# A change to a kernel

A Trainium2 kernel in raw Bass for eight cores. Each change is traced through the code before it is run; then its result is given, and at the end why.

## The reference

~~~python
import numpy as np
import jax
import jax.numpy as jnp
def _softmax(x, axis=-1):
    return jax.nn.softmax(x, axis=axis)
def _gelu(x):
    return jax.nn.gelu(x, approximate=True)
def _silu(x):
    return jax.nn.silu(x)
def _sigmoid(x):
    return jax.nn.sigmoid(x)
def _layernorm(x, axis=-1, eps=1e-05):
    m = jnp.mean(x, axis=axis, keepdims=True)
    v = jnp.var(x, axis=axis, keepdims=True)
    return (x - m) / jnp.sqrt(v + eps)
def _scatter_add(tgt, idx, src, axis=0):
    return tgt.at[idx].add(src)
def _segment_sum(src, seg, n):
    return jax.ops.segment_sum(src, seg, n)
kernel_name = 'mk_adaln_d1_jaxref_r4_1bcd97'
def setup_inputs(seed: int=0):
    np.random.seed(seed)
    _w = jnp.asarray
    def _L0_attn_setup():
        import jax, jax.numpy as jnp
        import numpy as np
        B, T, K, H = (2, 512, 256, 16)
        key = jax.random.key(seed)
        ks = jax.random.split(key, 9)
        sc = 0.02
        return {'x': jax.random.normal(ks[0], (B, T, K), dtype=jnp.float32), 'Wq_w': jax.random.normal(ks[1], (K, K), dtype=jnp.float32) * sc, 'Wq_b': jax.random.normal(ks[2], (K,), dtype=jnp.float32) * sc, 'Wk_w': jax.random.normal(ks[3], (K, K), dtype=jnp.float32) * sc, 'Wk_b': jax.random.normal(ks[4], (K,), dtype=jnp.float32) * sc, 'Wv_w': jax.random.normal(ks[5], (K, K), dtype=jnp.float32) * sc, 'Wv_b': jax.random.normal(ks[6], (K,), dtype=jnp.float32) * sc, 'Wo_w': jax.random.normal(ks[7], (K, K), dtype=jnp.float32) * sc, 'Wo_b': jax.random.normal(ks[8], (K,), dtype=jnp.float32) * sc}
    _L0_attn_in = _L0_attn_setup()
    def _L0_ffn_setup():
        import jax, jax.numpy as jnp
        import numpy as np
        E = 8
        K = 2
        D = 256
        B, N = (4, 1024)
        DC = 128
        key = jax.random.key(seed)
        ks = jax.random.split(key, 6)
        x = jax.random.normal(ks[0], (B, N, D), jnp.float32)
        cond = jax.random.normal(ks[1], (B, N, DC), jnp.float32)
        mask = jnp.ones((B, N), jnp.float32)
        W_shared = jax.random.normal(ks[2], (D, D), jnp.float32) * 0.02
        W_expert = jax.random.normal(ks[3], (D, D), jnp.float32) * 0.02
        W_gate = jax.random.normal(ks[4], (D, E - 1), jnp.float32) * 0.02
        bias = jnp.zeros((D,), jnp.float32)
        return dict(x=x, cond=cond, mask=mask, W_shared=W_shared, W_expert=W_expert, W_gate=W_gate, bias=bias)
    _L0_ffn_in = _L0_ffn_setup()
    _L0_c = _w((lambda *s: np.random.randn(*s).astype(np.float32) * 0.05)(4, 256))
    _L0_wmod = _w((lambda *s: np.random.randn(*s).astype(np.float32) * 0.05)(256, 6 * 256) * 256 ** (-0.5))
    _d = {'L0_attn_x': _L0_attn_in['x'], 'L0_attn_Wq_w': _L0_attn_in['Wq_w'], 'L0_attn_Wq_b': _L0_attn_in['Wq_b'], 'L0_attn_Wk_w': _L0_attn_in['Wk_w'], 'L0_attn_Wk_b': _L0_attn_in['Wk_b'], 'L0_attn_Wv_w': _L0_attn_in['Wv_w'], 'L0_attn_Wv_b': _L0_attn_in['Wv_b'], 'L0_attn_Wo_w': _L0_attn_in['Wo_w'], 'L0_attn_Wo_b': _L0_attn_in['Wo_b'], 'L0_ffn_cond': _L0_ffn_in['cond'], 'L0_ffn_mask': _L0_ffn_in['mask'], 'L0_ffn_W_shared': _L0_ffn_in['W_shared'], 'L0_ffn_W_expert': _L0_ffn_in['W_expert'], 'L0_ffn_W_gate': _L0_ffn_in['W_gate'], 'L0_ffn_bias': _L0_ffn_in['bias'], 'L0_c': _L0_c, 'L0_wmod': _L0_wmod}
    _x0 = _d['L0_attn_x']
    _d['L0_attn_x'] = jax.random.normal(jax.random.fold_in(jax.random.key(seed), 1), (4, 1024, 256), dtype=_x0.dtype)
    del _x0
    return _d
def reference(L0_attn_x, L0_attn_Wq_w, L0_attn_Wq_b, L0_attn_Wk_w, L0_attn_Wk_b, L0_attn_Wv_w, L0_attn_Wv_b, L0_attn_Wo_w, L0_attn_Wo_b, L0_ffn_cond, L0_ffn_mask, L0_ffn_W_shared, L0_ffn_W_expert, L0_ffn_W_gate, L0_ffn_bias, L0_c, L0_wmod):
    def _L0_attn_ref(x, Wq_w, Wq_b, Wk_w, Wk_b, Wv_w, Wv_b, Wo_w, Wo_b):
        import jax, jax.numpy as jnp
        import numpy as np
        B, T, K, H = (2, 512, 256, 16)
        b, t, k = x.shape
        h = H
        s = k // h
        q = x @ Wq_w.T + Wq_b
        kk = x @ Wk_w.T + Wk_b
        v = x @ Wv_w.T + Wv_b
        q = q.reshape(b, t, h, s).transpose(0, 2, 1, 3)
        kk = kk.reshape(b, t, h, s).transpose(0, 2, 1, 3)
        v = v.reshape(b, t, h, s).transpose(0, 2, 1, 3)
        dot = jnp.einsum('bhqd,bhkd->bhqk', q, kk)
        causal = jnp.tril(jnp.ones((t, t), dtype=bool))
        dot = jnp.where(causal, dot, -jnp.inf)
        dot = dot / jnp.sqrt(jnp.asarray(k, dot.dtype))
        attn = jax.nn.softmax(dot, axis=-1)
        out = jnp.einsum('bhqk,bhkd->bhqd', attn, v)
        out = out.transpose(0, 2, 1, 3).reshape(b, t, k)
        return out @ Wo_w.T + Wo_b
    def _L0_ffn_ref(x, cond, mask, W_shared, W_expert, W_gate, bias):
        import jax, jax.numpy as jnp
        import numpy as np
        E = 8
        K = 2
        D = 256
        B, N = (4, 1024)
        DC = 128
        b, n, d = x.shape
        T = b * n
        xf = x.reshape(T, d)
        scores = jax.nn.softmax(xf @ W_gate, axis=-1)
        expert_weights, _ = jax.lax.top_k(scores, K)
        expert_weights = expert_weights / expert_weights.sum(-1, keepdims=True)
        expert_indices = (jnp.arange(T * K) % E).reshape(T, K)
        te = expert_indices.reshape(-1)
        w = expert_weights.reshape(-1)
        capacity = K * T // E
        order = jnp.argsort(te, stable=True)
        sorted_e = te[order]
        hist = jnp.bincount(te, length=E)
        starts = jnp.concatenate([jnp.zeros((1,), hist.dtype), jnp.cumsum(hist)[:-1]])
        pos = jnp.arange(T * K) - starts[sorted_e]
        valid = pos < capacity
        dest = jnp.where(valid, sorted_e * capacity + pos, E * capacity)
        tok = order // K
        gathered = jnp.zeros((E * capacity + 1, d), x.dtype).at[dest].set(xf[tok])
        gathered = gathered[:-1]
        y = gathered @ W_expert.T
        contrib = w[order][:, None] * y[jnp.minimum(dest, E * capacity - 1)]
        moe_out = jnp.zeros((T, d), x.dtype).at[tok].add(jnp.where(valid[:, None], contrib, 0.0))
        shared = xf @ W_shared.T
        out = (shared + moe_out + bias).reshape(b, n, d)
        return out
    x = L0_attn_x
    mod = (_silu(L0_c) @ L0_wmod).reshape(L0_c.shape[0], 6, 1, -1)
    sa, ca, ga, sb, cb, gb = (mod[:, 0], mod[:, 1], mod[:, 2], mod[:, 3], mod[:, 4], mod[:, 5])
    ga = (2 * (ga >= 0) - 1) * jnp.maximum(jnp.abs(ga), 0.25)
    gb = (2 * (gb >= 0) - 1) * jnp.maximum(jnp.abs(gb), 0.25)
    h = _layernorm(x, axis=-1) * (1 + ca) + sa
    x = x + ga * _L0_attn_ref(h, L0_attn_Wq_w, L0_attn_Wq_b, L0_attn_Wk_w, L0_attn_Wk_b, L0_attn_Wv_w, L0_attn_Wv_b, L0_attn_Wo_w, L0_attn_Wo_b)
    h = _layernorm(x, axis=-1) * (1 + cb) + sb
    x = x + gb * _L0_ffn_ref(h, L0_ffn_cond, L0_ffn_mask, L0_ffn_W_shared, L0_ffn_W_expert, L0_ffn_W_gate, L0_ffn_bias)
    return x
_drawn_inputs = setup_inputs
def setup_inputs(seed=0):
    import zlib
    import numpy as np
    out = dict(_drawn_inputs(seed))
    spreads = {'L0_ffn_bias': (0.0, 0.31)}
    factors = {'L0_attn_Wq_w': 8.0,
     'L0_attn_Wq_b': 8.0,
     'L0_attn_Wk_w': 8.0,
     'L0_attn_Wk_b': 8.0,
     'L0_attn_Wv_w': 8.0,
     'L0_attn_Wv_b': 8.0,
     'L0_attn_Wo_w': 8.0,
     'L0_attn_Wo_b': 8.0,
     'L0_ffn_W_gate': 8.0}
    for name, (base, spread) in spreads.items():
        noise = np.random.default_rng([zlib.crc32(name.encode()), seed]).standard_normal(out[name].shape)
        drawn = base * np.exp(spread * noise) if base else spread * noise
        out[name] = jnp.asarray(drawn.astype(out[name].dtype))
    for name, factor in factors.items():
        out[name] = (out[name] * factor).astype(out[name].dtype)
    return out
~~~

## The kernel

This version passes the check below. Parts that the changes do not touch are left out, as marked.

~~~python
from contextlib import ExitStack
import concourse.bass as bass
from concourse import mybir
from concourse.alu_op_type import AluOpType as ALU
ACT = mybir.ActivationFunctionType
AX = mybir.AxisListType
F32 = mybir.dt.float32
BF16 = mybir.dt.bfloat16
P = 128
CORES = 8
B, T, D = 4, 1024, 256
SHARE = CORES // B
OWN = T // SHARE
H, DH = 16, 16
KT = D // P
NJ = T // P
XN = 2
OT = P // SHARE
NI = OWN // P
NC = 2
CJ, CI = NJ // NC, NI // NC
CK, CQ = T // NC, OWN // NC
BANK = 512
HG = 4
NG = H // HG
GROUPS = NC * NG
HT = H // KT
E_GATE = 7
# ... lines 29 to 31 left out
MASKED = -1.0e38
NPARTS = 3
Q_PARTS = (1, 2, 0, 0, 0, 1)
# ... lines 35 to 44 stand in the diff
    tiles = [[] for _ in range(NC)]
    for i in range(NI):
        seen = (i + 1) * 2 * P
        for piece, key0 in enumerate(range(0, seen, BANK)):
            keys = min(BANK, seen - key0)
            heads = BANK // keys
            tiles[i // CI] += [(i, piece, h, heads, key0, keys) for h in range(0, HG, heads)]
    return tiles
MAX_TILES = key_blocks()
PIECES = 1 + max(x[1] for c in MAX_TILES for x in c)
UNITS = [(c, t, j, max(0, OT * j - CQ * c), CQ - max(0, OT * j - CQ * c), j >= CJ * c)
         for c in range(NC) for t in range(NG) for j in range(CJ * (c + 1))]
NU = len(UNITS)
FIRST_UNIT = {g: next(u for u, x in enumerate(UNITS) if NG * x[0] + x[1] == g) for g in range(GROUPS)}
LAST_UNIT = {g: max(u for u, x in enumerate(UNITS) if NG * x[0] + x[1] == g) for g in range(GROUPS)}
# ... lines 60 to 62 left out
QK_ORDER = (("k", 0), ("q", 0), ("k", 1), ("q", 1))
def group(c, t):
    return NG * c + t
# ... lines 66 to 73 stand in the diff
    store 0 3 2, late, store 1 0 0, store 1 0 1, qk 1 1, score 0 0 2, score 0 0 3, score 0 1 1,
    score 0 0 4, store 1 0 2, store 1 1 0, score 0 0 5, score 0 1 2, split 0 0 0, store 1 1 1, part 1 0 1, qk 1 3,
    part 1 0 2, part 1 1 1, bvo, qk 1 2, store 1 1 2, m 0 0, split 0 0 1, store 1 3 0, split 0 0 2, part 1 1 2,
    split 0 0 3, split 0 0 4, part 1 2 1, score 0 1 3, score 0 1 4, score 0 1 5, v 1 1, split 0 1 0,
    split 0 1 1,
attend 0, split 0 1 2, split 0 1 3, split 0 1 4, score 0 2 0, score 0 2 1, store 1 2 0, store 1 2 1,
attend 1, store 1 2 2, score 0 2 2, score 0 2 3,
attend 2, score 0 2 4, part 1 2 2,
# ... lines 82 to 135 left out
PLAN = [tuple(int(x) if x.isdigit() else x for x in step.split()) for step in ORDER.replace("\n", " ").split(",")]
# ... lines 137 to 157 left out
    return ("part", *arg, 1) if what == "qk" and arg[0] == 0 else tile
# ... lines 159 to 161 left out
def banks():
    first, last = PLAN.index(("attend", 0)), PLAN.index(("weigh", NU - 1))
    bank, before, held, in_scores, turn = {}, {}, {}, {}, {"first": 0, "beside": 0, "last": 0}
# ... lines 165 to 169 left out
        bank[x], before[x] = n, held.get(n)
# ... lines 171 to 175 left out
def adaln_block(nc, x, xo, c_t, wmod, wq_t, wk_t, wv_t, wo_t, wse_t, wgate, bqkv_t, rows, drop_key, out):
    with ExitStack() as ctx:
        def sb(name, shape, dt=F32):
            return ctx.enter_context(nc.sbuf_tensor(name, shape, dt))
        def pb(name, shape, dt=F32):
            return ctx.enter_context(nc.psum_tensor(name, shape, dt))
        def sem(name):
            return ctx.enter_context(nc.semaphore(name))
# ... lines 184 to 199 left out
        silu = sb("silu", [P, KT])
        silu_b = sb("silu_b", [P, KT, P])
        modc = sb("modc", [P, 2, 2, KT])
        gate_bc = sb("gate_bc", [P, 2, D])
        gsign = sb("gsign", [P, 2, D])
        gabs = sb("gabs", [P, 2, D])
# ... lines 206 to 214 stand in the diff
        ht = sb("ht", [P, KT, T])
        stats = [sb("ln0_st", [P, NJ, 6]), sb("ln1_st", [P, NI, 6])]
        mv = [sb("ln0_mv_", [P, NJ, 2]), sb("ln1_mv_", [P, NI, 2])]
        ve = [sb("ln0_ve", [P, NJ]), sb("ln1_ve", [P, NI])]
        rstd = [sb("ln0_rs", [P, NJ]), sb("ln1_rs", [P, NI])]
        stage = [sb(f"stage{n}", [P, CK if n % 2 == 0 else CQ]) for n in range(4)]
        rest = [sb(f"rest{n}", [P, CK if n % 2 == 0 else CQ]) for n in range(4)]
        parts = [[sb(f"parts{c}_{n}", [P, NPARTS, CK if n % 2 == 0 else CQ], BF16) for n in range(4)] for c in range(NC)]
        v = sb("v", [P, NJ, H, DH + 1])
        qs = sb("qs", [ALL_ROWS, NC, H, CQ], BF16)
        ks = sb("ks", [ALL_ROWS, H, T], BF16)
# ... lines 226 to 232 stand in the diff
        on = sb("on", [P, NI, H, DH])
        ont = sb("ont", [P, NI, KT, P])
        x1 = sb("x1", [P, NI, D])
        xn2 = sb("xn2", [P, NI, D])
        ht2 = sb("ht2", [P, KT, OWN])
# ... lines 238 to 256 left out
        x_loaded = [sem(f"x_loaded{n}") for n in range(NJ // XN)]
        c_loaded = sem("c_loaded")
        wm_loaded = [sem(f"wm_loaded{n}") for n in range(2)]
# ... lines 260 to 270 stand in the diff
        slot_dropped = sem("slot_dropped")
        bv_spread = sem("bv_spread")
        drop_loaded = sem("drop_loaded")
# ... lines 274 to 281 left out
        tile_act = sem("tile_act")
# ... lines 283 to 287 left out
        part_ready = [[sem(f"part{p}_ready{c}") for p in range(NPARTS)] for c in range(NC)]
# ... lines 289 to 307 left out
        def bank_of(tile):
            return work[BANK_OF[tile]]
        block = ctx.enter_context(nc.Block())
        @block.sync
        def _(sp):
            def store(c, n, part):
                which, mt = QK_ORDER[n]
                heads = slice(mt * HT, (mt + 1) * HT)
# ... lines 316 to 358 left out
        def _(pool):
            def consts():
# ... lines 361 to 365 left out
                for m in (ident, ident_b):
                    pool.affine_select(out=m[:, :], in_=m[:, :], compare_op=ALU.not_equal, fill=1.0, base=0,
                                       pattern=[[-1, P]], channel_multiplier=1).then_inc(pool_const, 1)
                pool.affine_select(out=mask_b[:, :], in_=mask_b[:, :], compare_op=ALU.is_ge, fill=MASKED, base=1,
                                   pattern=[[-1, 2 * P]], channel_multiplier=2).then_inc(pool_const, 1)
                pool.memset(v[:, :, :, DH:DH + 1], 1.0).then_inc(pool_const, 1)
            def rstd_of(s, c):
                n = 1 if s else CJ
                rows_of = slice(n * c, n * c + n)
# ... lines 375 to 392 left out
            def gates():
                taken(pool, ("gbc",))
                pool.tensor_scalar(gsign[:, :, :], gate_bc[:, :, :], 0.0, 2.0, ALU.is_ge, ALU.mult).then_inc(gate_step, 1)
                pool.wait_ge(gate_step, 1)
                pool.tensor_scalar(gsign[:, :, :], gsign[:, :, :], 1.0, None, ALU.subtract).then_inc(gate_step, 1)
# ... lines 398 to 403 left out
            def scale(n):
# ... lines 405 to 411 left out
                elif n == 1:
                    for k in range(KT):
                        pool.tensor_tensor(wse_g[:, k, :, :], wse[:, k, :, :],
                                           gate_bc[:, 1:2, :].to_broadcast([P, 2, D]), ALU.mult).then_inc(scaled, 1)
                else:
                    pool.wait_ge(scaled, 1)
                    for c in range(NC):
                        to = x1[:, CI * c:CI * c + CI, :]
                        pool.tensor_tensor(to, to, gbias[:, 0:1, :].to_broadcast([P, CI, D]),
                                           ALU.add).then_inc(wo_biased, 1)
            def add_bias(i):
                pool.wait_ge(xn_ready[1][i], 1)
                pool.tensor_tensor(x1[:, i, :], x1[:, i, :], gbias[:, 1, :], ALU.add).then_inc(ffn_biased, 1)
            def mask_unit(u):
                pool.wait_ge(exp_done, u + 1)
# ... lines 427 to 446 stand in the diff
                    (rest_of if arg[2] == 1 else third_part)(arg[1])
                elif what == "gbc":
                    gates()
                elif what == "scale":
                    scale(*arg)
                elif what == "norm" and arg[0] == 1 and arg[1] < LAST_I:
                    i = arg[1]
                    pool.wait_ge(ln_rstd[1][i], 2)
                    pool.tensor_scalar(xn2[:, i, :], x1[:, i, :], mv[1][:, i, 0:1], rstd[1][:, i:i + 1],
                                       ALU.subtract, ALU.mult).then_inc(xn_ready[1][i], 1)
# ... lines 457 to 461 left out
        def _(act):
            def modulate(c, k):
# ... lines 464 to 467 left out
                act.activation(ht[:, k, c * CK:(c + 1) * CK], bank_of(("h", c, k)), ACT.Identity,
                               bias=modc[:, 0, 0, k:k + 1], scale=modc[:, 0, 1, k:k + 1]).then_inc(tile_act, 1)
            def modulate2(i, k):
# ... lines 471 to 474 left out
                act.activation(ht2[:, k, i * P:(i + 1) * P], bank_of(("h2", i, k))[:, 0:P], ACT.Identity,
                               bias=modc[:, 1, 0, k:k + 1], scale=modc[:, 1, 1, k:k + 1]).then_inc(tile_act, 1)
            def first_part(c, n):
                which, mt = QK_ORDER[n]
                bias = bqk[:, 0 if which == "q" else 1, mt:mt + 1]
# ... lines 480 to 482 left out
                act.activation(parts[c][n][:, 0, :], bank, ACT.Identity, bias=bias).then_inc(part_ready[c][0], 1)
                if c == 1:
                    act.activation(stage[n][:, :], bank, ACT.Identity, bias=bias).then_inc(tile_act, 1)
            def second_part(n):
                act.wait_ge(rest_ready, n + 1)
                act.activation(parts[1][n][:, 1, :], rest[n][:, :], ACT.Copy).then_inc(part_ready[1][1], 1)
            def values(c, n):
# ... lines 490 to 493 left out
                act.activation(v[:, j:j + 2, :, 0:DH], bank_of(("v", c, n)).rearrange("p (j h d) -> p j h d", j=2, d=DH),
                               ACT.Copy).then_inc(tile_act, 1)
            def exps(u):
                c, t, j, first, width, masked = UNITS[u]
                if u >= NP_BUF:
                    act.wait_ge(pv_done, u - NP_BUF + 1)
                act.wait_ge(st_mm, u + 1)
                act.activation(probs[u % NP_BUF][:, :, 0:width], ps_t[u % 2][:, :, 0:width], ACT.Exp,
# ... lines 502 to 528 stand in the diff
                elif what == "h" and taker((what, *arg)) == "act":
                    modulate(*arg)
                elif what == "h2" and taker((what, *arg)) == "act":
                    modulate2(*arg)
                elif what == "qk":
                    first_part(*arg)
                elif what == "part" and arg[0] == 1 and arg[2] == 1:
# ... lines 536 to 538 left out
                elif what == "gbc":
                    tile_wait(act, ("gbc",))
                    act.activation(gate_bc[:, :, :].rearrange("p e d -> p (e d)"), bank_of(("gbc",)),
                                   ACT.Copy).then_inc(tile_act, 1)
# ... lines 543 to 550 left out
                elif what == "on" and taker((what, *arg)) == "act":
                    i, k = arg
                    tile_wait(act, ("on", i, k))
                    act.activation(ont[:, i, k, :], bank_of(("on", i, k))[:, 0:P], ACT.Copy).then_inc(tile_act, 1)
                elif what == "gsoft":
                    i, = arg
                    act.wait_ge(g_step[i], 1)
                    act.activation(lexp[:, i, 0:E_GATE], bank_of(("gate", i))[:, 0:E_GATE], ACT.Exp, bias=lmin[:, i:i + 1],
                                   accum_out=lsum[:, i:i + 1]).then_inc(tile_act, 1)
        @block.vector
        def _(dve):
            def statistics(s, src, i, c):
                dve.bn_stats(stats[s][:, i, :], src).then_inc(ln_stats[s][c], 1)
            def rows_of(i):
# ... lines 565 to 584 left out
            def modulation(half):
                tile_wait(dve, ("modc", half))
                bank = bank_of(("modc", half))
                dve.tensor_copy(modc[:, half, 0, :], bank[:, 0:KT]).then_inc(mod_step, 1)
                dve.tensor_scalar(modc[:, half, 1, :], bank[:, KT:2 * KT], 1.0, None, ALU.add).then_inc(tile_dve, 1)
            def modulate2(i, k):
# ... lines 591 to 593 left out
                dve.tensor_scalar(ht2[:, k, i * P:(i + 1) * P], bank_of(("h2", i, k))[:, 0:P], modc[:, 1, 1, k:k + 1],
                                  modc[:, 1, 0, k:k + 1], ALU.mult, ALU.add).then_inc(tile_dve, 1)
            def modulate(c, k):
# ... lines 597 to 599 left out
                dve.tensor_scalar(ht[:, k, c * CK:(c + 1) * CK], bank_of(("h", c, k)), modc[:, 0, 1, k:k + 1],
                                  modc[:, 0, 0, k:k + 1], ALU.mult, ALU.add).then_inc(tile_dve, 1)
            def parts_of(n, part):
                which, mt = QK_ORDER[n]
                to = parts[0][n]
                if part == 1:
                    bias = bqk[:, 0 if which == "q" else 1, mt:mt + 1]
                    wide = CK if which == "k" else CQ
                    dve.wait_ge(part_ready[0][0], n + 1)
                    dve.scalar_tensor_tensor(out=rest[n][:, :], in0=bank_of(("qk", 0, n))[:, 0:wide], scalar=bias,
                                             in1=to[:, 0, :], op0=ALU.add, op1=ALU.subtract).then_inc(tile_dve, 1)
                    taken(dve, ("qk", 0, n))
                    dve.tensor_copy(to[:, 1, :], rest[n][:, :]).then_inc(part_ready[0][1], 1)
                else:
                    dve.wait_ge(part_ready[0][1], n + 1)
                    dve.tensor_tensor(to[:, 2, :], rest[n][:, :], to[:, 1, :],
                                      ALU.subtract).then_inc(part_ready[0][2], 1)
            def maximum(c, t, k):
                i, piece, h0, heads, key0, keys = MAX_TILES[c][k]
                tile_wait(dve, ("score", c, t, k))
                dve.tensor_reduce(mpart[:, t % 2, h0:h0 + heads, i - CI * c, piece],
                                  bank_of(("score", c, t, k))[:, 0:heads * keys].rearrange("p (h n) -> p h n", h=heads),
# ... lines 622 to 644 stand in the diff
                bank = bank_of(("turn", c, t))[:, 0:CI * P].rearrange("p (i h r) -> p i h r", i=CI, h=HG)
                g = group(c, t)
                dve.reciprocal(rec[:, g, :, :], bank[:, :, :, DH]).then_inc(rec_ready, 1)
                dve.wait_ge(rec_ready, g + 1)
                dve.tensor_tensor(on[:, CI * c:CI * c + CI, HG * t:HG * t + HG, :], bank[:, :, :, 0:DH],
                                  rec[:, g, :, :].rearrange("p i (h o) -> p i h o", o=1).to_broadcast([P, CI, HG, DH]),
                                  ALU.mult).then_inc(tile_dve, 1)
            def output(i, k):
# ... lines 653 to 657 left out
                dve.tensor_tensor(x1[:, i, :], bank_of(("wo", i, k))[:, 0:D], x1[:, i, :], ALU.add).then_inc(tile_dve, 1)
            def gate_top(*blocks):
# ... lines 660 to 669 left out
                for i in blocks:
                    dve.wait_ge(g_step[i], 4)
                    dve.tensor_tensor(tsum[:, i:i + 1], top8[:, i, 0:1], top8[:, i, 1:2], ALU.add).then_inc(g_step[i], 1)
# ... lines 673 to 679 left out
                for i in blocks:
                    dve.wait_ge(g_step[i], 7)
                    dve.tensor_tensor(wsum[:, i:i + 1], wtop[:, i, 0:1], wtop[:, i, 1:2], ALU.add).then_inc(g_step[i], 1)
            def base(i):
# ... lines 684 to 688 left out
                dve.tensor_tensor(y[:, i, :], bank_of(("ffn", i, 0))[:, 0:D], x1[:, i, :], ALU.add).then_inc(tile_dve, 1)
            def finish(i):
                taken(dve, ("ffn", i, 0))
                tile_wait(dve, ("ffn", i, 1))
                dve.wait_ge(g_step[i], 8)
# ... lines 694 to 723 stand in the diff
                dve.wait_ge(silu_step, 2)
                dve.reciprocal(ect[:, :], ect[:, :]).then_inc(silu_step, 1)
                dve.wait_ge(silu_step, 3)
                dve.tensor_tensor(silu[:, :], ct[:, :], ect[:, :], ALU.mult).then_inc(silu_step, 1)
            consts()
# ... lines 729 to 739 stand in the diff
                elif what == "stats":
                    first_norm(*arg)
                elif what == "stats2":
# ... lines 743 to 756 left out
                elif what == "spread":
                    dve.wait_ge(silu_step, 4)
                    dve.tensor_copy(silu_b[:, :, :], silu[:, :].rearrange("p (k o) -> p k o", o=1)
                                    .to_broadcast([P, KT, P])).then_inc(silu_step, 1)
                    dve.wait_ge(wk_loaded, 32)
                    dve.tensor_copy(bv_b[:, :, :], bqkv[:, 2, :].rearrange("p (k o) -> p k o", o=1)
                                    .to_broadcast([P, KT, P])).then_inc(bv_spread, 1)
                elif what == "bvo":
                    tile_wait(dve, ("bvo",))
                    dve.tensor_tensor(bob_bc[:, 0, :], bob_bc[:, 0, :], bank_of(("bvo",))[:, 0:D],
                                      ALU.add).then_inc(tile_dve, 1)
# ... lines 768 to 797 left out
        def _(pe):
# ... lines 799 to 802 left out
            def modulation(half):
# ... lines 804 to 808 left out
                for m in ((MOD_SB, MOD_CB) if half else (MOD_SA, MOD_CA)):
                    for f in range(KT):
                        for k in range(KT):
                            mm = pe.matmul(bank[:, n:n + 1], wm[:, k, m, f * P:(f + 1) * P], silu[:, k:k + 1],
# ... lines 813 to 815 left out
            def spread_gates():
# ... lines 817 to 819 left out
                for e, m in enumerate((MOD_GA, MOD_GB)):
                    for k in range(KT):
                        mm = pe.matmul(bank[:, e * D:(e + 1) * D], silu_b[:, k, :], wm[:, k, m, :],
                                       start=(k == 0), stop=(k == KT - 1))
                mm.then_inc(tile_mm, 1)
            def value_bias():
# ... lines 826 to 828 left out
                for k in range(KT):
                    mm = pe.matmul(bank[:, 0:D], bv_b[:, k, :], wo[:, k, :], start=(k == 0), stop=(k == KT - 1))
                mm.then_inc(tile_mm, 1)
            def transpose_h(c, k):
                bank = claim(("h", c, k))
                for q in range(CJ):
                    pe.wait_ge(xn_ready[0][c], q + 1)
                    mm = pe.transpose(bank[:, q * P:(q + 1) * P], xn[:, CJ * c + q, k * P:(k + 1) * P], ident[:, :])
                mm.then_inc(tile_mm, 1)
            def project_qk(c, n):
# ... lines 839 to 841 left out
                for k in range(KT):
                    taken(pe, ("h", c, k))
                    keys = ht[:, k, c * CK:(c + 1) * CK]
                    if which == "k":
                        mm = pe.matmul(bank, wk[:, k, mt * P:(mt + 1) * P], keys, start=(k == 0), stop=(k == KT - 1))
                    else:
                        mm = pe.matmul(bank[:, 0:CQ], wq[:, k, mt * P:(mt + 1) * P],
                                       keys.rearrange("p (n s) -> p n s", s=SHARE)[:, :, 0],
                                       start=(k == 0), stop=(k == KT - 1))
                mm.then_inc(tile_mm, 1)
            def values(c, n):
# ... lines 853 to 855 left out
                for i in range(2):
                    j = CJ * c + 2 * n + i
                    for k in range(KT):
                        mm = pe.matmul(bank[:, i * D:(i + 1) * D], ht[:, k, j * P:(j + 1) * P], wv[:, k, :],
                                       start=(k == 0), stop=(k == KT - 1))
                mm.then_inc(tile_mm, 1)
            def scores(c, t, k):
                i, piece, h0, heads, key0, keys = MAX_TILES[c][k]
                if k == 0:
# ... lines 865 to 867 left out
                    if t == 0:
                        pe.wait_ge(q_tailed[c], 1)
                        pe.wait_ge(slot_dropped, 1)
# ... lines 871 to 873 left out
                for h in range(heads):
                    mm = pe.matmul(bank[:, h * keys:(h + 1) * keys], qs[:, c, HG * t + h0 + h, q0:q0 + P],
                                   ks[:, HG * t + h0 + h, key0:key0 + keys],
                                   start=(h == 0), stop=(h == heads - 1 and not diagonal))
                if diagonal:
                    to = bank[:, 0:heads * keys].rearrange("p (h n) -> p h n", h=heads)[:, :, keys - 2 * P:keys]
                    mm = pe.matmul(to, ident_b[:, :], mask_b[:, :].rearrange("p (o n) -> p o n", o=1)
                                   .to_broadcast([P, heads, 2 * P]), start=False, stop=True)
                mm.then_inc(tile_mm, 1)
# ... lines 883 to 890 stand in the diff
                if u == FIRST_UNIT[group(c, t)]:
                    taken(pe, ("m", c, t))
                if u < 2:
# ... lines 894 to 898 left out
                for h in range(HG):
                    mm = pe.matmul(ps_t[u % 2][:, h, 0:width], ks[:, HG * t + h, j * P:(j + 1) * P],
                                   qs[:, c, HG * t + h, first:CQ], start=True, stop=True)
                mm.then_inc(st_mm, 1)
            def weigh(u):
                c, t, j, first, width, masked = UNITS[u]
# ... lines 905 to 912 left out
                for h in range(HG):
                    mm = pe.matmul(ps_o[32 * h:32 * h + DH + 1, first:CQ], v[:, j, HG * t + h, :],
                                   probs[u % NP_BUF][:, h, 0:width], start=(j == 0), stop=(u == LAST_UNIT[g]))
                mm.then_inc(pv_done, 1)
            def turn(c, t):
# ... lines 918 to 920 left out
                for i in range(CI):
                    mm = pe.transpose(bank[:, i * P:(i + 1) * P], ot[:, g % 2, i * P:(i + 1) * P], ident[:, :])
# ... lines 923 to 948 left out
            def gate_logits(i):
# ... lines 950 to 952 left out
                for k in range(KT):
                    mm = pe.matmul(bank[:, 0:E_GATE], ht2[:, k, i * P:(i + 1) * P], wg[:, k, :],
# ... lines 955 to 966 left out
            def fill(n):
# ... lines 968 to 1007 left out
def kernel(L0_attn_x, L0_attn_Wq_w, L0_attn_Wq_b, L0_attn_Wk_w, L0_attn_Wk_b, L0_attn_Wv_w, L0_attn_Wv_b,
# ... lines 1009 to 1022 left out
    shared = {
# ... lines 1024 to 1028 left out
        "rows": np.concatenate([np.asarray(a) for a in (L0_attn_Wo_b, L0_ffn_bias)]).reshape(1, 2 * D),
    }
    x_all, c_all = np.asarray(L0_attn_x), np.asarray(L0_c)
    in_maps = []
    for core in range(CORES):
        b, parity = divmod(core, SHARE)
        own, other = x_all[b, parity::SHARE], x_all[b, 1 - parity::SHARE]
# ... lines 1036 to 1042 stand in the diff
            for n, a in in_maps[0].items()}
    args["out"] = nc.dram_tensor("out", (OWN, D), F32, kind="ExternalOutput").ap()
    adaln_block(nc, **args)
    r = run_bass_kernel_spmd(nc, in_maps, core_ids=list(range(CORES)))
    both = [np.stack([r.results[SHARE * b + parity]["out"] for parity in range(SHARE)], 1) for b in range(B)]
    return np.stack([x.reshape(T, D) for x in both])
~~~

## The check

Each version is built for the chip and then run in the instruction-level simulator with its race detector on. The run must end, and the outputs must be finite and agree with the reference within bounds. A version can fail by a data race, a semaphore race, a deadlock, NaN or inf, wrong values, a read of memory that it has not written, or a refusal by the build. The simulator fills memory that was never written with NaN and refuses most reads of bytes that still belong to an earlier tile. The race detector takes semaphore waits and drains, with what follows from them, as order. Queue order serves between TensorE's matmuls and transposes, except in the row-tile case below; on another engine it does not order a compute instruction's write after an earlier compute instruction's read, whatever the distance. It also counts as data races, when nothing orders them, two engines on one PSUM bank and 32-partition quadrant, reads included; two matmuls from different row tiles of one tiling mode into one bank and quadrant; and two Pool instructions in which different Q7 cores both read or both write the same 16 partitions, the cores being counted from each operand's start partition. A wait on an engine's compute instruction covers its earlier compute instructions. Most reads of SBUF or PSUM bytes last written under another tensor's name are refused, padding included.

## Change 1, to the kernel above

~~~diff
--- before.py
+++ after.py
@@ -35,10 +35,9 @@
 K_PARTS = (0, 0, 0, 1, 2, 1)
 ROWS = DH * len(Q_PARTS)
 M_ROW = ROWS
-MROWS = NPARTS
-QB = 64
+MROWS = HG * NPARTS
 K_ROW = M_ROW + MROWS
-ALL_ROWS = K_ROW + OWN // QB
+ALL_ROWS = K_ROW + 1
 TAIL = ALL_ROWS - ROWS
 MOD_SA, MOD_CA, MOD_GA, MOD_SB, MOD_CB, MOD_GB = range(6)
 def key_blocks():
@@ -66,8 +65,9 @@
 def masked_before(u):
     return sum(x[5] for x in UNITS[:u + 1])
 ORDER = """
-fill 0, silu, band, ones, k_tails 0 8, k_tails 8 4, stats 0, k_tails 12 4, norm 0 0, rstd 0 0, store 0 0 0,
-    q_tails 0, q_tails 1, modc 0, h 0 0, h 0 1, drop_key, spread, part 0 0 1, part 0 0 2, store 0 0 1, store 0 0 2, store 0 1 0, part 0 1 1, store 0 1 1, store 0 1 2, fill 1,
+fill 0, silu, heads_rows, k_tails 0, k_tails 1, k_tails 2, stats 0, k_tails 3, norm 0 0, rstd 0 0, store 0 0 0,
+    q_tails 0, q_tails 1, modc 0, h 0 0, h 0 1, drop_key, spread, part 0 0 1, part 0 0 2, store 0 0 1, store 0 0 2,
+    store 0 1 0, part 0 1 1, store 0 1 1, store 0 1 2, fill 1,
     fill 2, part 0 1 2, part 0 2 1, stats 1, qk 0 0, rstd 0 1, qk 0 1, qk 0 2, part 0 2 2,
     norm 0 1, store 0 2 0, qk 0 3, store 0 3 0, store 0 2 1, part 0 3 1, store 0 2 2, gbc, v 0 0,
     v 0 1, modc 1, h 1 0, h 1 1, part 0 3 2, store 0 3 1, score 0 0 0, score 0 1 0, score 0 0 1, qk 1 0, v 1 0,
@@ -206,9 +206,9 @@
         ident = sb("ident", [P, P])
         ident_b = sb("ident_b", [P, P], BF16)
         mask_b = sb("mask_b", [P, 2 * P], BF16)
-        drop = sb("drop", [P, 1])
-        k_tail = sb("k_tail", [P, T], BF16)
-        q_tail = sb("q_tail", [P, OWN], BF16)
+        drop = sb("drop", [P, HG])
+        of_head = sb("of_head", [P, HG + 1])
+        blank = sb("blank", [P, T], BF16)
         nhalf = sb("nhalf", [P, CJ])
         xs = sb("xs", [P, NJ, D])
         xn = sb("xn", [P, NJ, D])
@@ -226,7 +226,7 @@
         mpart = sb("mpart", [P, 2, HG, CI, PIECES])
         mx = sb("mx", [P, 2, HG * CI])
         mrest = sb("mrest", [P, 2, HG * CI])
-        m3 = sb("m3", [P, 2, HG * CI, MROWS], BF16)
+        m3 = sb("m3", [P, 2, CI, HG, NPARTS], BF16)
         probs = [sb(f"probs{i}", [P, HG, CQ]) for i in range(NP_BUF)]
         ot = sb("ot", [P, 2, CQ])
         rec = sb("rec", [P, GROUPS, CI, HG])
@@ -260,11 +260,8 @@
         wk_loaded = sem("wk_loaded")
         wq_loaded = sem("wq_loaded")
         wv_loaded = sem("wv_loaded")
-        k_cleared = sem("k_cleared")
-        q_cleared = sem("q_cleared")
-        k_banded = sem("k_banded")
-        q_banded = sem("q_banded")
-        k_ones = sem("k_ones")
+        blanked = sem("blanked")
+        head_step = sem("head_step")
         k_tailed_act = sem("k_tailed_act")
         k_tailed_dve = sem("k_tailed_dve")
         q_tailed = [sem(f"q_tailed{c}") for c in range(NC)]
@@ -427,20 +424,19 @@
                 pr = probs[u % NP_BUF][:, :, 0:OT]
                 pool.affine_select(out=pr, in_=pr, compare_op=ALU.is_ge, fill=0.0, base=1,
                                    pattern=[[0, HG], [2, OT]], channel_multiplier=-1).then_inc(mask_done, 1)
-            def band():
-                pool.wait_ge(k_cleared, 1)
-                rows_of = k_tail[:, :].rearrange("p (b n) -> p b n", n=SHARE * QB)
-                pool.affine_select(out=rows_of, in_=rows_of, compare_op=ALU.not_equal, fill=MASKED,
-                                   base=K_ROW - 1, pattern=[[1, T // (SHARE * QB)], [0, SHARE * QB]],
-                                   channel_multiplier=-1).then_inc(k_banded, 1)
-                pool.wait_ge(q_cleared, 1)
-                pool.affine_select(out=q_tail[:, :], in_=q_tail[:, :], compare_op=ALU.is_ge, fill=0.0,
-                                   base=QB - QB * K_ROW - 1, pattern=[[-1, OWN]], channel_multiplier=QB
-                                   ).then_inc(q_banded, 1)
+            def heads_rows():
+                pool.memset(of_head[:, :], 1.0).then_inc(head_step, 1)
+                pool.wait_ge(head_step, 1)
+                pool.affine_select(out=of_head[:, :], in_=of_head[:, :], compare_op=ALU.is_ge, fill=0.0, base=-M_ROW,
+                                   pattern=[[-NPARTS, HG + 1]], channel_multiplier=1).then_inc(head_step, 1)
+                pool.wait_ge(head_step, 2)
+                pool.affine_select(out=of_head[:, :], in_=of_head[:, :], compare_op=ALU.is_ge, fill=0.0,
+                                   base=M_ROW + NPARTS - 1, pattern=[[NPARTS, HG + 1]], channel_multiplier=-1
+                                   ).then_inc(head_step, 1)
             consts()
             for what, *arg in PLAN:
-                if what == "band":
-                    band()
+                if what == "heads_rows":
+                    heads_rows()
                 elif what == "rstd":
                     rstd_of(*arg)
                 elif what == "part" and arg[0] == 1:
@@ -502,27 +498,31 @@
                                scale=SCORE_SCALE).then_inc(exp_done, 1)
             def maxima_rows(c, t):
                 tile_wait(act, ("m", c, t))
-                act.activation(qs[M_ROW:M_ROW + MROWS, c, HG * t:HG * (t + 1), :].rearrange("p h n -> p (h n)"),
-                               bank_of(("m", c, t)).bitcast(BF16)[M_ROW:M_ROW + MROWS, :], ACT.Copy).then_inc(tile_act, 1)
+                act.activation(qs[M_ROW:M_ROW + MROWS, c, HG * t:HG * (t + 1), :],
+                               bank_of(("m", c, t)).bitcast(BF16)[M_ROW:M_ROW + MROWS, 0:CQ]
+                               .rearrange("p (o n) -> p o n", o=1).to_broadcast([MROWS, HG, CQ]), ACT.Copy
+                               ).then_inc(tile_act, 1)
             def group_out(g):
                 act.wait_ge(pv_done, LAST_UNIT[g] + 1)
                 if g >= 2:
                     tile_wait(act, ("turn", (g - 2) // NG, (g - 2) % NG))
                 act.activation(ot[:, g % 2, :], ps_o[:, 0:CQ], ACT.Copy).then_inc(po_evac, 1)
-            def k_tails(first, heads):
-                act.wait_ge(k_ones, 1)
-                act.activation(ks[M_ROW:ALL_ROWS, first:first + heads, :],
-                               k_tail[M_ROW:ALL_ROWS, :].rearrange("p (o n) -> p o n", o=1)
-                               .to_broadcast([TAIL, heads, T]), ACT.Copy).then_inc(k_tailed_act, 1)
+            def k_tails(h):
+                act.wait_ge(blanked, 1)
+                act.wait_ge(head_step, 3)
+                act.activation(ks[M_ROW:ALL_ROWS, h:H:HG, :],
+                               blank[M_ROW:ALL_ROWS, :].rearrange("p (o n) -> p o n", o=1)
+                               .to_broadcast([TAIL, NG, T]), ACT.Identity, bias=of_head[M_ROW:ALL_ROWS, h:h + 1]
+                               ).then_inc(k_tailed_act, 1)
             def q_tails(c):
-                act.wait_ge(q_banded, 1)
                 act.activation(qs[M_ROW:ALL_ROWS, c, :, :],
-                               q_tail[M_ROW:ALL_ROWS, c * CQ:(c + 1) * CQ].rearrange("p (o n) -> p o n", o=1)
-                               .to_broadcast([TAIL, H, CQ]), ACT.Copy).then_inc(q_tailed[c], 1)
+                               blank[M_ROW:ALL_ROWS, 0:CQ].rearrange("p (o n) -> p o n", o=1)
+                               .to_broadcast([TAIL, H, CQ]), ACT.Identity, bias=of_head[M_ROW:ALL_ROWS, HG:HG + 1]
+                               ).then_inc(q_tailed[c], 1)
             act.wait_ge(c_loaded, 16)
             act.activation(ect[:, :], ct[:, :], ACT.Exp, scale=-1.0).then_inc(silu_step, 1)
             for what, *arg in PLAN:
-                if what == "k_tails" and arg[0] == 0:
+                if what == "k_tails" and arg[0] < 2:
                     k_tails(*arg)
                 elif what == "q_tails" and arg[0] == 1:
                     q_tails(*arg)
@@ -622,23 +622,23 @@
                                   AX.X, ALU.max).then_inc(tile_dve, 1)
             def split_maxima(c, t, step):
                 b = t % 2
-                pieces, p3 = mpart[:, b, :, :, :].rearrange("p h i a -> p (h i) a"), m3[:, b, :, :]
-                least, left = mx[:, b, :], mrest[:, b, :]
+                pieces, p3 = mpart[:, b, :, :, :], m3[:, b, :, :, :].rearrange("p i h r -> p h i r")
+                least, left = (x[:, b, :].rearrange("p (h i) -> p h i", h=HG) for x in (mx, mrest))
                 if step == 0:
                     taken(dve, ("score", c, t, len(MAX_TILES[c]) - 1))
                     ins = dve.tensor_reduce(least, pieces, AX.X, ALU.max, negate=True)
                 elif step == 1:
                     if group(c, t) >= 2:
                         tile_wait(dve, ("m", (group(c, t) - 2) // NG, (group(c, t) - 2) % NG))
-                    ins = dve.tensor_reduce(p3[:, :, 0], pieces, AX.X, ALU.max, negate=True)
+                    ins = dve.tensor_reduce(p3[:, :, :, 0], pieces, AX.X, ALU.max, negate=True)
                 elif step == 2:
                     dve.wait_ge(m_step[b], M_STEPS * (group(c, t) // 2) + 2)
-                    ins = dve.tensor_tensor(left, least, p3[:, :, 0], ALU.subtract)
+                    ins = dve.tensor_tensor(left, least, p3[:, :, :, 0], ALU.subtract)
                 elif step == 3:
-                    ins = dve.tensor_tensor(p3[:, :, 1], least, p3[:, :, 0], ALU.subtract)
+                    ins = dve.tensor_tensor(p3[:, :, :, 1], least, p3[:, :, :, 0], ALU.subtract)
                 elif step == 4:
                     dve.wait_ge(m_step[b], M_STEPS * (group(c, t) // 2) + 4)
-                    ins = dve.tensor_tensor(p3[:, :, 2], left, p3[:, :, 1], ALU.subtract)
+                    ins = dve.tensor_tensor(p3[:, :, :, 2], left, p3[:, :, :, 1], ALU.subtract)
                 ins.then_inc(m_step[b], 1)
             def turn(c, t):
                 tile_wait(dve, ("turn", c, t))
@@ -694,30 +694,29 @@
                 dve.scalar_tensor_tensor(out=res[:, i, :], in0=bank_of(("ffn", i, 1))[:, 0:D], scalar=wsum[:, i:i + 1],
                                          in1=y[:, i, :], op0=ALU.mult, op1=ALU.add).then_inc(tile_dve, 1)
             def consts():
-                dve.memset(k_tail[:, :], 0.0).then_inc(k_cleared, 1)
-                dve.memset(q_tail[:, :], 1.0).then_inc(q_cleared, 1)
+                dve.memset(blank[:, :], 0.0).then_inc(blanked, 1)
                 dve.memset(mpart[:, :, :, :, :], MASKED).then_inc(dve_const, 1)
                 dve.memset(score[:, :, E_GATE:], -1.0).then_inc(dve_const, 1)
                 dve.memset(ps_o[:, 0:CQ], 0.0).then_inc(dve_const, 1)
             def drop_slot():
                 dve.wait_ge(drop_loaded, 16)
-                dve.wait_ge(k_tailed_act, 1)
+                dve.wait_ge(k_tailed_act, 2)
                 dve.wait_ge(k_tailed_dve, 2)
-                dve.tensor_copy(ks[M_ROW:ALL_ROWS, :, 1:2], drop[M_ROW:ALL_ROWS, :].rearrange("p (h o) -> p h o", o=1)
-                                 .to_broadcast([TAIL, H, 1])).then_inc(slot_dropped, 1)
-            def ones():
-                dve.wait_ge(k_banded, 1)
-                dve.memset(k_tail[M_ROW:M_ROW + MROWS, :], 1.0).then_inc(k_ones, 1)
-            def k_tails(first, heads):
-                dve.wait_ge(k_ones, 1)
-                dve.tensor_copy(ks[M_ROW:ALL_ROWS, first:first + heads, :],
-                                k_tail[M_ROW:ALL_ROWS, :].rearrange("p (o n) -> p o n", o=1)
-                                .to_broadcast([TAIL, heads, T])).then_inc(k_tailed_dve, 1)
+                dve.tensor_copy(ks[M_ROW:ALL_ROWS, :, 1:2].rearrange("p (t h) o -> p t (h o)", h=HG),
+                                drop[M_ROW:ALL_ROWS, :].rearrange("p (o h) -> p o h", o=1)
+                                .to_broadcast([TAIL, NG, HG])).then_inc(slot_dropped, 1)
+            def k_tails(h):
+                dve.wait_ge(blanked, 1)
+                dve.wait_ge(head_step, 3)
+                dve.tensor_scalar(ks[M_ROW:ALL_ROWS, h:H:HG, :],
+                                  blank[M_ROW:ALL_ROWS, :].rearrange("p (o n) -> p o n", o=1)
+                                  .to_broadcast([TAIL, NG, T]), of_head[M_ROW:ALL_ROWS, h:h + 1], None, ALU.add
+                                  ).then_inc(k_tailed_dve, 1)
             def q_tails(c):
-                dve.wait_ge(q_banded, 1)
-                dve.tensor_copy(qs[M_ROW:ALL_ROWS, c, :, :],
-                                q_tail[M_ROW:ALL_ROWS, c * CQ:(c + 1) * CQ].rearrange("p (o n) -> p o n", o=1)
-                                .to_broadcast([TAIL, H, CQ])).then_inc(q_tailed[c], 1)
+                dve.tensor_scalar(qs[M_ROW:ALL_ROWS, c, :, :],
+                                  blank[M_ROW:ALL_ROWS, 0:CQ].rearrange("p (o n) -> p o n", o=1)
+                                  .to_broadcast([TAIL, H, CQ]), of_head[M_ROW:ALL_ROWS, HG:HG + 1], None, ALU.add
+                                  ).then_inc(q_tailed[c], 1)
             def silu_of_c():
                 dve.wait_ge(silu_step, 1)
                 dve.tensor_scalar(ect[:, :], ect[:, :], 1.0, None, ALU.add).then_inc(silu_step, 1)
@@ -729,11 +728,9 @@
             for what, *arg in PLAN:
                 if what == "silu":
                     silu_of_c()
-                elif what == "ones":
-                    ones()
                 elif what == "drop_key":
                     drop_slot()
-                elif what == "k_tails" and arg[0] > 0:
+                elif what == "k_tails" and arg[0] >= 2:
                     k_tails(*arg)
                 elif what == "q_tails" and arg[0] == 0:
                     q_tails(*arg)
@@ -883,8 +880,9 @@
             def transpose_maxima(c, t):
                 bank = claim(("m", c, t)).bitcast(BF16)
                 pe.wait_ge(m_step[t % 2], M_STEPS * (group(c, t) // 2 + 1))
-                for n in range(HG * CI):
-                    mm = pe.transpose(bank[M_ROW:M_ROW + MROWS, n * P:(n + 1) * P], m3[:, t % 2, n, :], ident_b[:, :])
+                for i in range(CI):
+                    mm = pe.transpose(bank[M_ROW:M_ROW + MROWS, i * P:(i + 1) * P],
+                                      m3[:, t % 2, i, :, :].rearrange("p h r -> p (h r)"), ident_b[:, :])
                 mm.then_inc(tile_mm, 1)
             def attend(u):
                 c, t, j, first, width, masked = UNITS[u]
@@ -1036,7 +1034,9 @@
         if parity == 0:
             other = np.concatenate([other[:1], other[:-1]])
         pairs = np.stack([own, other], 1).reshape(T, D)
-        drop_key = np.array([[1.0]] * MROWS + [[0.0]] * (TAIL - MROWS - 1) + [[0.0 if parity else MASKED]], np.float32)
+        drop_key = np.zeros((TAIL, HG), np.float32)
+        drop_key[0:MROWS] = np.repeat(np.eye(HG), NPARTS, 0)
+        drop_key[TAIL - 1] = 0.0 if parity else MASKED
         in_maps.append(dict(shared, x=pairs, xo=rows(own), c_t=columns(c_all[b]), drop_key=drop_key))
     nc = bacc.Bacc("TRN2", target_bir_lowering=False, num_devices=1)
     args = {n: nc.dram_tensor(n, a.shape, mybir.dt.from_np(a.dtype), kind="ExternalInput").ap()
~~~

### Trace

1. The diff, hunk by hunk.
   - Constants: MROWS 3→12 and QB is gone. M_ROW=96, K_ROW=108, ALL_ROWS=109 (was 107), TAIL=13.
   - ORDER: `band`, `ones` and the three-way k_tails give way to `heads_rows` and `k_tails 0..3`.
   - SBUF: `drop` [P,4], `of_head` [P,5], `blank` [P,T] bf16; k_tail and q_tail are gone; m3 becomes [P,2,CI,HG,3].
   - Semaphores: five removed, `blanked` and `head_step` added.
   - Pool: `heads_rows` replaces `band`.
   - ACT: maxima_rows, k_tails, q_tails and the dispatch.
   - DVE: split_maxima, consts, drop_slot, k_tails, q_tails.
   - PE: transpose_maxima makes CI transposes in place of HG*CI.
   - Host: drop_key is (13,4).

2. Contents of `of_head`. After memset 1.0, the first select keeps where -96 - 3h + p >= 0, so p >= 96+3h. The second keeps where 98 + 3h - p >= 0, so p <= 98+3h. Column 0 has ones on rows 96–98, column 2 on 102–104, column 3 on 105–107. Column HG=4 has ones on 108–110, of which only 108 lies inside TAIL. Each Pool step increments head_step, with waits for 1 and 2 between them, and consumers wait for 3. Nothing else increments it in the printed code, so 3 is reachable and means finished.

3. Does dropping the band lose causality? The old band put MASKED on key block b (128 keys) for queries n < 64b. In attend, first = max(0, 64j - 256c), so queries below 64j are never computed. Example: c=0, j=3 gives first=192, width 64. The 64 diagonal columns are still cut by the Pool select on `probs`. In scores, the last piece covers the last 256 keys of seen=(i+1)*256, and mask_b keeps n <= 2p+1 over all 256. Query p=10 keeps keys up to 21, which already excludes the second 128-key block that the band cut. Earlier pieces lie wholly in the past. The line defining `diagonal` is not printed, but it is untouched. The band was redundant.

4. Product of the tail rows before the maxima. q_tails writes 0 + of_head column 4: rows 96–107 are 0, row 108 is 1. ks for h has ones on rows 96+3h..98+3h, and 0 on row 108. The raw score gets 0. Old q_tail was also 0 on M rows, since for p=K_ROW-1 the condition asks n <= -1. The maxima therefore still see plain scores.

5. Product after maxima. The transpose of m3[:, b, i, :, :] as [128,12] puts part r of head h on row 96+3h+r, columns i*128+p. maxima_rows spreads that [12,256] over four heads. The key head HG*t+h comes from slice h:16:4 (h=1 gives 1,5,9,13), so its ones sit exactly on rows 3h..3h+2. Query head h thus picks its own three parts, and the other nine rows give finite times zero. The maxima are finite, as each row sees at least one unmasked key. The values are right.

6. Transpose legality. Output bank[96:108, 0:128] and [128:256] in bf16: 12 partitions from 96 fit the quadrant ending at 127. The pairs are aligned 4-byte words, 128 elements from even starts, so each element lands at its own address. The Trainium skill's PSUM page says 2-byte transposes never accumulate, so two into one bank are harmless. ACT reads only columns 0:CQ=256, all just written. The input dtype equals that of the BF16 view.

7. split_maxima shapes. pieces is [P,4,2,PIECES]; the X reduction gives [P,4,2]. `least` and `left` are 8 elements split as (h i) with h=4, matching. p3 is permuted i,h,r → h,i,r, so p3[:,:,:,0] is [P,4,2] with steps 3 and 12. Three free dimensions at most. The waits at +2, +4 and the `m` of group g-2 remain; m_step still rises one per step. The reuse of m3 slot t%2 is closed by `tile_wait(dve, ("m", (group(c, t) - 2) // NG, ...))`.

8. Removed waits: k_ones, k_banded, q_banded, k_cleared, q_cleared. Does q_tails now read blank or of_head without a wait? On ACT the order is k_tails 0, k_tails 1, q_tails 1; the first executes `act.wait_ge(blanked, 1)` and `act.wait_ge(head_step, 3)`. On DVE it is k_tails 2, k_tails 3, q_tails 0, with the same waits in front, DVE's own memset included. Both tables are constants afterwards, so no later write can collide. Ordered.

9. drop_slot. ACT increments k_tailed_act twice (h=0,1) and DVE increments k_tailed_dve twice (h=2,3). The waits for 2 and 2 cover all four writers before slot 1 is overwritten. Scores wait for slot_dropped and q_tailed[c] when t==0, and attend follows on the same in-order PE through the maxima. The output [13,16,1] becomes [13,4,4] with t outer and h inner. The input `drop` [13,4] is broadcast with o=1 to [13,4,4]. The `(h o)` group merges a size-1 dimension, which is well defined as a pattern: step T, count 4. Host rows 3h..3h+2 have 1 in column h, matching of_head; row 12 is 0 or MASKED, falling on partition 108 where q is 1. Slot 1 is masked for parity 0 as before. The DMA line into drop is not printed.

10. Write-after-read on qs. ACT's maxima_rows writes rows 96–107 of group (c,t) after tile_wait("m"), whose transposes follow that group's scores on PE. Matmuls complete in program order, as the skill's tensor page says, so the scores' reads are over. attend's first unit calls taken("m"). The wider 12 rows change no dependency.

11. Operands. ACT Identity has a [13,1] fp32 bias at partition 96; DVE tensor_scalar has an fp32 pointer scalar at 96 and bf16 in/out in SBUF. The start partitions agree with the data. Outputs are [13,4,1024] and [13,16,256], both legal ranks. Contraction over 109 partitions reads ks/qs rows 0–95 from the stores and 96–108 from tails; row 108 is covered by ALL_ROWS slices, so nothing is unwritten. Did the two extra rows miss a writer? Both k_tails and q_tails span M_ROW:ALL_ROWS, so no.

12. Deadlock. heads_rows waits only on itself. ACT's k_tails need DVE consts, which wait for nothing. DVE's silu needs ACT's first Exp, issued before ACT's PLAN loop. drop_slot needs ACT k_tails, which do not depend on DVE beyond consts. No cycle. Space falls by roughly 1 KiB per partition, from q_tail's removal.

13. Weighing. No fault is found. The riskiest new access is q_tails reading of_head with no wait of its own, closed by `wait_ge(head_step, 3)` in the preceding k_tails on each engine. What risk remains is in the builder taking the stepped head slice and the size-1 merge in drop_slot. The forecast is that the check passes.

Verdict before the run: it passes the check (chance of passing: 85 in 100).

### Result

The version passed the check. It also gave the right result on a Trainium2 chip.

## Why change 1 passed

A near version produced NaN or inf:

~~~text
NonfiniteError: dt.float32@ps_t0_set:[[1024, 128], [1, 1024]]_acted has 58420 nonfinite elements, 44.5709228515625%
~~~

From that version to this one (the hunks that bear on the fault; 3 others are left out):

~~~diff
--- before.py
+++ after.py
@@ -37,7 +37,6 @@
 M_ROW = ROWS
 MROWS = HG * NPARTS
-QB = 64
 K_ROW = M_ROW + MROWS
-ALL_ROWS = K_ROW + OWN // QB
+ALL_ROWS = K_ROW + 1
 TAIL = ALL_ROWS - ROWS
 MOD_SA, MOD_CA, MOD_GA, MOD_SB, MOD_CB, MOD_GB = range(6)
@@ -433,24 +429,13 @@
                 pool.wait_ge(head_step, 1)
                 pool.affine_select(out=of_head[:, :], in_=of_head[:, :], compare_op=ALU.is_ge, fill=0.0, base=-M_ROW,
-                                   pattern=[[-NPARTS, HG]], channel_multiplier=1).then_inc(head_step, 1)
+                                   pattern=[[-NPARTS, HG + 1]], channel_multiplier=1).then_inc(head_step, 1)
                 pool.wait_ge(head_step, 2)
                 pool.affine_select(out=of_head[:, :], in_=of_head[:, :], compare_op=ALU.is_ge, fill=0.0,
-                                   base=M_ROW + NPARTS - 1, pattern=[[NPARTS, HG]], channel_multiplier=-1
+                                   base=M_ROW + NPARTS - 1, pattern=[[NPARTS, HG + 1]], channel_multiplier=-1
                                    ).then_inc(head_step, 1)
-            def band():
-                pool.wait_ge(k_cleared, 1)
-                rows_of = k_tail[:, :].rearrange("p (b n) -> p b n", n=SHARE * QB)
-                pool.affine_select(out=rows_of, in_=rows_of, compare_op=ALU.not_equal, fill=MASKED,
-                                   base=K_ROW - 1, pattern=[[1, T // (SHARE * QB)], [0, SHARE * QB]],
-                                   channel_multiplier=-1).then_inc(k_banded, 1)
-                pool.wait_ge(q_cleared, 1)
-                pool.affine_select(out=q_tail[:, :], in_=q_tail[:, :], compare_op=ALU.is_ge, fill=0.0,
-                                   base=QB - QB * K_ROW - 1, pattern=[[-1, OWN]], channel_multiplier=QB
-                                   ).then_inc(q_banded, 1)
             consts()
             for what, *arg in PLAN:
-                if what == "band":
+                if what == "heads_rows":
                     heads_rows()
-                    band()
                 elif what == "rstd":
                     rstd_of(*arg)
@@ -524,15 +509,15 @@
                 act.activation(ot[:, g % 2, :], ps_o[:, 0:CQ], ACT.Copy).then_inc(po_evac, 1)
             def k_tails(h):
-                act.wait_ge(k_banded, 1)
+                act.wait_ge(blanked, 1)
                 act.wait_ge(head_step, 3)
                 act.activation(ks[M_ROW:ALL_ROWS, h:H:HG, :],
-                               k_tail[M_ROW:ALL_ROWS, :].rearrange("p (o n) -> p o n", o=1)
+                               blank[M_ROW:ALL_ROWS, :].rearrange("p (o n) -> p o n", o=1)
                                .to_broadcast([TAIL, NG, T]), ACT.Identity, bias=of_head[M_ROW:ALL_ROWS, h:h + 1]
                                ).then_inc(k_tailed_act, 1)
             def q_tails(c):
-                act.wait_ge(q_banded, 1)
                 act.activation(qs[M_ROW:ALL_ROWS, c, :, :],
-                               q_tail[M_ROW:ALL_ROWS, c * CQ:(c + 1) * CQ].rearrange("p (o n) -> p o n", o=1)
-                               .to_broadcast([TAIL, H, CQ]), ACT.Copy).then_inc(q_tailed[c], 1)
+                               blank[M_ROW:ALL_ROWS, 0:CQ].rearrange("p (o n) -> p o n", o=1)
+                               .to_broadcast([TAIL, H, CQ]), ACT.Identity, bias=of_head[M_ROW:ALL_ROWS, HG:HG + 1]
+                               ).then_inc(q_tailed[c], 1)
             act.wait_ge(c_loaded, 16)
             act.activation(ect[:, :], ct[:, :], ACT.Exp, scale=-1.0).then_inc(silu_step, 1)
@@ -710,6 +695,5 @@
                                          in1=y[:, i, :], op0=ALU.mult, op1=ALU.add).then_inc(tile_dve, 1)
             def consts():
-                dve.memset(k_tail[:, :], 0.0).then_inc(k_cleared, 1)
-                dve.memset(q_tail[:, :], 1.0).then_inc(q_cleared, 1)
+                dve.memset(blank[:, :], 0.0).then_inc(blanked, 1)
                 dve.memset(mpart[:, :, :, :, :], MASKED).then_inc(dve_const, 1)
                 dve.memset(score[:, :, E_GATE:], -1.0).then_inc(dve_const, 1)
@@ -723,15 +707,15 @@
                                 .to_broadcast([TAIL, NG, HG])).then_inc(slot_dropped, 1)
             def k_tails(h):
-                dve.wait_ge(k_banded, 1)
+                dve.wait_ge(blanked, 1)
                 dve.wait_ge(head_step, 3)
                 dve.tensor_scalar(ks[M_ROW:ALL_ROWS, h:H:HG, :],
-                                  k_tail[M_ROW:ALL_ROWS, :].rearrange("p (o n) -> p o n", o=1)
+                                  blank[M_ROW:ALL_ROWS, :].rearrange("p (o n) -> p o n", o=1)
                                   .to_broadcast([TAIL, NG, T]), of_head[M_ROW:ALL_ROWS, h:h + 1], None, ALU.add
                                   ).then_inc(k_tailed_dve, 1)
             def q_tails(c):
-                dve.wait_ge(q_banded, 1)
-                dve.tensor_copy(qs[M_ROW:ALL_ROWS, c, :, :],
-                                q_tail[M_ROW:ALL_ROWS, c * CQ:(c + 1) * CQ].rearrange("p (o n) -> p o n", o=1)
-                                .to_broadcast([TAIL, H, CQ])).then_inc(q_tailed[c], 1)
+                dve.tensor_scalar(qs[M_ROW:ALL_ROWS, c, :, :],
+                                  blank[M_ROW:ALL_ROWS, 0:CQ].rearrange("p (o n) -> p o n", o=1)
+                                  .to_broadcast([TAIL, H, CQ]), of_head[M_ROW:ALL_ROWS, HG:HG + 1], None, ALU.add
+                                  ).then_inc(q_tailed[c], 1)
             def silu_of_c():
                 dve.wait_ge(silu_step, 1)
~~~

The likeliest break is a key tail row holding anything but its head's ones. After `maxima_rows`, query rows 96–107 hold all four heads' parts, so any other value there multiplies a real number. `dve.memset(blank[:, :], 0.0)` keeps it right: the key tail becomes 0 plus the `of_head` column.

The near version took that base from `k_tail` after `band()`. Its select with `base=K_ROW - 1` fills MASKED where p = 107 + block, so block 0 lands on row 107, head 3's third part. The kernel before the change had the same offset (row 98), but `dve.memset(k_tail[M_ROW:M_ROW + MROWS, :], 1.0)` in `ones` overwrote it afterwards. The near version has no such step.

The raw scores survived, because q row 107 was still 0. In the unit for keys 0–127, -1e38 times a negative third part gives a huge positive score, and Exp overflows. The count fits: 58420 = 127 × 460. Key slot 1 is spared because `drop_slot` rewrites it, and 460 = 4 heads × 115 queries. That all four heads fail on the same queries is inferred from the shared row. The rule comes from the code; the message names the `ps_t0` exponential.

The trace in hindsight. The forecast was right. Steps 2, 4 and 5 decided it: the placement of the ones on tail rows 3h..3h+2, zero q rows before the maxima, and "the other nine rows give finite times zero". Step 5 is true only because `blank` is 0; its memset is not quoted there. Step 3 correctly found the band redundant, though it did not see that block 0 of the band fell on an M row and was repaired by `ones`. Step 3 leaned on the unprinted `diagonal` line, and step 9 on the unprinted DMA into `drop`. The pass, in the simulator and on the chip, settles step 13's doubt about the stepped head slice and the size-1 merge.

To carry over. When a change removes a later overwrite or reuses rows of a mask table, compute which partition the select's base fills first, and check that value against every operand row it later multiplies, after the maxima are written as well as before.
